# First-layer V product for windows after the first: a runtime branch on PE between full-width and half-width matmuls

A Trainium2 kernel in Tile, reviewed for correctness before it was run.

## The reference

~~~python
import numpy as np
import jax
import jax.numpy as jnp
def _softmax(x, axis=-1):
    return jax.nn.softmax(x, axis=axis)
def _gelu(x):
    return jax.nn.gelu(x, approximate=True)
def _silu(x):
    return jax.nn.silu(x)
def _sigmoid(x):
    return jax.nn.sigmoid(x)
def _layernorm(x, axis=-1, eps=1e-05):
    m = jnp.mean(x, axis=axis, keepdims=True)
    v = jnp.var(x, axis=axis, keepdims=True)
    return (x - m) / jnp.sqrt(v + eps)
def _scatter_add(tgt, idx, src, axis=0):
    return tgt.at[idx].add(src)
def _segment_sum(src, seg, n):
    return jax.ops.segment_sum(src, seg, n)
kernel_name = 'mk_cond_resid_d1_seqx_r2_6b83ad'
def setup_inputs(seed: int=0):
    np.random.seed(seed)
    _w = jnp.asarray
    def _rec_inputs():
        import jax
        import jax.numpy as jnp
        _rk = jax.random.key(seed)
        x = 7.22e-05 + 1 * jax.random.normal(jax.random.fold_in(_rk, 1), (16, 512, 512), jnp.float32)
        _lenS = 512 - jax.random.randint(jax.random.fold_in(_rk, 7), (16,), 0, max(1, 512 // 4) + 1, jnp.int32)
        _lenS2 = 512 - jax.random.randint(jax.random.fold_in(_rk, 8), (16,), 0, max(1, 512 // 4) + 1, jnp.int32)
        itok_BxS_0_999 = jax.random.randint(jax.random.fold_in(_rk, 11), (16, 512), 0, 500, jnp.int32)
        itok_BxS_0_4 = jax.random.randint(jax.random.fold_in(_rk, 12), (16, 512), 0, 5, jnp.int32)
        cond_512 = 0.00199304 + 1.00034 * jax.random.normal(jax.random.fold_in(_rk, 14), (16, 256), jnp.float32)
        cond_64 = 0.0990542 + 1.04422 * jax.random.normal(jax.random.fold_in(_rk, 15), (16, 64), jnp.float32)
        fside_Bx32_0 = -0.136436 + 0.990155 * jax.random.normal(jax.random.fold_in(_rk, 16), (16, 32), jnp.float32)
        _validS = jnp.arange(512)[None, :] < _lenS[:, None]
        _validS2 = jnp.arange(512)[None, :] < _lenS2[:, None]
        _causal = jnp.tril(jnp.ones((512, 512), dtype=bool))
        mask_BxS_ik0 = jnp.where(jnp.broadcast_to(_validS[:, :], (16, 512)), 0, 1).astype(jnp.int32)
        return (x, itok_BxS_0_999, itok_BxS_0_4, cond_512, cond_64, fside_Bx32_0, mask_BxS_ik0)
    x, itok_BxS_0_999, itok_BxS_0_4, cond_512, cond_64, fside_Bx32_0, mask_BxS_ik0 = _rec_inputs()
    def _L0_cond_setup():
        import jax, jax.numpy as jnp
        import numpy as np
        EPS = 1e-05
        def _ln(x, g, b):
            m = jnp.mean(x, axis=-1, keepdims=True)
            v = jnp.mean((x - m) ** 2, axis=-1, keepdims=True)
            return (x - m) * jax.lax.rsqrt(v + EPS) * g + b
        def _mlp_ln(s, W1, b1, W2, b2, g, b):
            h = jax.nn.silu(s @ W1 + b1) @ W2 + b2
            return _ln(h, g, b)
        key = jax.random.key(seed)
        B, S, D = (4, 1024, 512)
        MEM, NOI, RES = (256, 64, 32)
        ks = jax.random.split(key, 40)
        ki = iter(range(40))
        def nrm(shape, scale=0.02):
            return jax.random.normal(ks[next(ki)], shape, jnp.float32) * scale
        def gamma(shape):
            return jnp.ones(shape, jnp.float32) + nrm(shape)
        inp = {'x': jax.random.normal(ks[next(ki)], (B, S, D), jnp.float32), 'pathway_ids': jax.random.randint(ks[next(ki)], (B, S), 0, 500), 'compartment_ids': jax.random.randint(ks[next(ki)], (B, S), 0, 5), 'time_steps': jax.random.randint(ks[next(ki)], (B, S), 0, 5), 'scale_type': jax.random.randint(ks[next(ki)], (B, S), 0, 3), 'memory_state': jax.random.normal(ks[next(ki)], (B, MEM), jnp.float32), 'noise_state': jax.random.normal(ks[next(ki)], (B, NOI), jnp.float32), 'resource_state': jax.random.normal(ks[next(ki)], (B, RES), jnp.float32), 'pw_g': gamma((500, D)), 'pw_b': nrm((500, D)), 'cp_g': gamma((5, D)), 'cp_b': nrm((5, D)), 'tm_g': gamma((5, D)), 'tm_b': nrm((5, D)), 'ms_g': gamma((3, D)), 'ms_b': nrm((3, D)), 'mem_W1': nrm((MEM, D)), 'mem_b1': jnp.zeros((D,)), 'mem_W2': nrm((D, D)), 'mem_b2': jnp.zeros((D,)), 'mem_g': gamma((D,)), 'mem_be': jnp.zeros((D,)), 'noi_W1': nrm((NOI, D)), 'noi_b1': jnp.zeros((D,)), 'noi_W2': nrm((D, D)), 'noi_b2': jnp.zeros((D,)), 'noi_g': gamma((D,)), 'noi_be': jnp.zeros((D,)), 'res_W1': nrm((RES, D)), 'res_b1': jnp.zeros((D,)), 'res_W2': nrm((D, D)), 'res_b2': jnp.zeros((D,)), 'res_g': gamma((D,)), 'res_be': jnp.zeros((D,)), 'int_W1': nrm((6 * D, D)), 'int_b1': jnp.zeros((D,)), 'int_W2': nrm((D, D)), 'int_b2': jnp.zeros((D,)), 'int_g': gamma((D,)), 'int_be': jnp.zeros((D,)), 'aw': jnp.ones((6,), jnp.float32) / 6.0}
        return inp
    _L0_cond_all = _L0_cond_setup()
    _L0_cond_in = {k: v for k, v in _L0_cond_all.items() if k in ('pw_g', 'pw_b', 'cp_g', 'cp_b', 'tm_g', 'tm_b', 'ms_g', 'ms_b', 'mem_W1', 'mem_b1', 'mem_W2', 'mem_b2', 'mem_g', 'mem_be', 'noi_W1', 'noi_b1', 'noi_W2', 'noi_b2', 'noi_g', 'noi_be', 'res_W1', 'res_b1', 'res_W2', 'res_b2', 'res_g', 'res_be', 'int_W1', 'int_b1', 'int_W2', 'int_b2', 'int_g', 'int_be', 'aw')}
    del _L0_cond_all
    return {'x': x, 'itok_BxS_0_999': itok_BxS_0_999, 'itok_BxS_0_4': itok_BxS_0_4, 'cond_512': cond_512, 'cond_64': cond_64, 'fside_Bx32_0': fside_Bx32_0, 'mask_BxS_ik0': mask_BxS_ik0, 'L0_cond_pw_g': _L0_cond_in['pw_g'], 'L0_cond_pw_b': _L0_cond_in['pw_b'], 'L0_cond_cp_g': _L0_cond_in['cp_g'], 'L0_cond_cp_b': _L0_cond_in['cp_b'], 'L0_cond_tm_g': _L0_cond_in['tm_g'], 'L0_cond_tm_b': _L0_cond_in['tm_b'], 'L0_cond_ms_g': _L0_cond_in['ms_g'], 'L0_cond_ms_b': _L0_cond_in['ms_b'], 'L0_cond_mem_W1': _L0_cond_in['mem_W1'], 'L0_cond_mem_b1': _L0_cond_in['mem_b1'], 'L0_cond_mem_W2': _L0_cond_in['mem_W2'], 'L0_cond_mem_b2': _L0_cond_in['mem_b2'], 'L0_cond_mem_g': _L0_cond_in['mem_g'], 'L0_cond_mem_be': _L0_cond_in['mem_be'], 'L0_cond_noi_W1': _L0_cond_in['noi_W1'], 'L0_cond_noi_b1': _L0_cond_in['noi_b1'], 'L0_cond_noi_W2': _L0_cond_in['noi_W2'], 'L0_cond_noi_b2': _L0_cond_in['noi_b2'], 'L0_cond_noi_g': _L0_cond_in['noi_g'], 'L0_cond_noi_be': _L0_cond_in['noi_be'], 'L0_cond_res_W1': _L0_cond_in['res_W1'], 'L0_cond_res_b1': _L0_cond_in['res_b1'], 'L0_cond_res_W2': _L0_cond_in['res_W2'], 'L0_cond_res_b2': _L0_cond_in['res_b2'], 'L0_cond_res_g': _L0_cond_in['res_g'], 'L0_cond_res_be': _L0_cond_in['res_be'], 'L0_cond_int_W1': _L0_cond_in['int_W1'], 'L0_cond_int_b1': _L0_cond_in['int_b1'], 'L0_cond_int_W2': _L0_cond_in['int_W2'], 'L0_cond_int_b2': _L0_cond_in['int_b2'], 'L0_cond_int_g': _L0_cond_in['int_g'], 'L0_cond_int_be': _L0_cond_in['int_be'], 'L0_cond_aw': _L0_cond_in['aw']}
def reference(x, itok_BxS_0_999, itok_BxS_0_4, cond_512, cond_64, fside_Bx32_0, mask_BxS_ik0, L0_cond_pw_g, L0_cond_pw_b, L0_cond_cp_g, L0_cond_cp_b, L0_cond_tm_g, L0_cond_tm_b, L0_cond_ms_g, L0_cond_ms_b, L0_cond_mem_W1, L0_cond_mem_b1, L0_cond_mem_W2, L0_cond_mem_b2, L0_cond_mem_g, L0_cond_mem_be, L0_cond_noi_W1, L0_cond_noi_b1, L0_cond_noi_W2, L0_cond_noi_b2, L0_cond_noi_g, L0_cond_noi_be, L0_cond_res_W1, L0_cond_res_b1, L0_cond_res_W2, L0_cond_res_b2, L0_cond_res_g, L0_cond_res_be, L0_cond_int_W1, L0_cond_int_b1, L0_cond_int_W2, L0_cond_int_b2, L0_cond_int_g, L0_cond_int_be, L0_cond_aw):
    import jax
    import jax.numpy as jnp
    def _L0_cond_ref(x, pathway_ids, compartment_ids, time_steps, scale_type, memory_state, noise_state, resource_state, pw_g, pw_b, cp_g, cp_b, tm_g, tm_b, ms_g, ms_b, mem_W1, mem_b1, mem_W2, mem_b2, mem_g, mem_be, noi_W1, noi_b1, noi_W2, noi_b2, noi_g, noi_be, res_W1, res_b1, res_W2, res_b2, res_g, res_be, int_W1, int_b1, int_W2, int_b2, int_g, int_be, aw):
        import jax, jax.numpy as jnp
        import numpy as np
        EPS = 1e-05
        def _ln(x, g, b):
            m = jnp.mean(x, axis=-1, keepdims=True)
            v = jnp.mean((x - m) ** 2, axis=-1, keepdims=True)
            return (x - m) * jax.lax.rsqrt(v + EPS) * g + b
        def _mlp_ln(s, W1, b1, W2, b2, g, b):
            h = jax.nn.silu(s @ W1 + b1) @ W2 + b2
            return _ln(h, g, b)
        h = _ln(x, pw_g[pathway_ids], pw_b[pathway_ids])
        h = _ln(h, cp_g[compartment_ids], cp_b[compartment_ids])
        t = _ln(x, tm_g[time_steps], tm_b[time_steps])
        m = x + _mlp_ln(memory_state, mem_W1, mem_b1, mem_W2, mem_b2, mem_g, mem_be)[:, None, :]
        n = x + _mlp_ln(noise_state, noi_W1, noi_b1, noi_W2, noi_b2, noi_g, noi_be)[:, None, :]
        r = x + _mlp_ln(resource_state, res_W1, res_b1, res_W2, res_b2, res_g, res_be)[:, None, :]
        s = _ln(x, ms_g[scale_type], ms_b[scale_type])
        w = jax.nn.softmax(aw)
        cat = jnp.concatenate([w[0] * h, w[1] * t, w[2] * m, w[3] * n, w[4] * r, w[5] * s], axis=-1)
        return _mlp_ln(cat, int_W1, int_b1, int_W2, int_b2, int_g, int_be)
    x = x + _L0_cond_ref(x, itok_BxS_0_999, itok_BxS_0_4, itok_BxS_0_4, mask_BxS_ik0, cond_512, cond_64, fside_Bx32_0, L0_cond_pw_g, L0_cond_pw_b, L0_cond_cp_g, L0_cond_cp_b, L0_cond_tm_g, L0_cond_tm_b, L0_cond_ms_g, L0_cond_ms_b, L0_cond_mem_W1, L0_cond_mem_b1, L0_cond_mem_W2, L0_cond_mem_b2, L0_cond_mem_g, L0_cond_mem_be, L0_cond_noi_W1, L0_cond_noi_b1, L0_cond_noi_W2, L0_cond_noi_b2, L0_cond_noi_g, L0_cond_noi_be, L0_cond_res_W1, L0_cond_res_b1, L0_cond_res_W2, L0_cond_res_b2, L0_cond_res_g, L0_cond_res_be, L0_cond_int_W1, L0_cond_int_b1, L0_cond_int_W2, L0_cond_int_b2, L0_cond_int_g, L0_cond_int_be, L0_cond_aw)
    return x
_drawn_inputs = setup_inputs
def setup_inputs(seed=0):
    import zlib
    import numpy as np
    out = dict(_drawn_inputs(seed))
    spreads = {'L0_cond_mem_b1': (0.0, 0.412),
     'L0_cond_mem_b2': (0.0, 0.1),
     'L0_cond_mem_be': (0.0, 0.8),
     'L0_cond_noi_b1': (0.0, 0.314),
     'L0_cond_noi_b2': (0.0, 0.1),
     'L0_cond_noi_be': (0.0, 0.703),
     'L0_cond_res_b1': (0.0, 0.378),
     'L0_cond_res_b2': (0.0, 0.1),
     'L0_cond_res_be': (0.0, 0.708),
     'L0_cond_int_b1': (0.0, 0.1),
     'L0_cond_int_b2': (0.0, 0.1),
     'L0_cond_int_be': (0.0, 0.1),
     'L0_cond_aw': (0.1666666716337204, 0.6)}
    factors = {'L0_cond_pw_g': 8.0,
     'L0_cond_pw_b': 8.0,
     'L0_cond_cp_g': 8.0,
     'L0_cond_cp_b': 8.0,
     'L0_cond_tm_g': 8.0,
     'L0_cond_tm_b': 8.0,
     'L0_cond_ms_g': 8.0,
     'L0_cond_ms_b': 8.0,
     'L0_cond_mem_g': 8.0,
     'L0_cond_noi_g': 8.0,
     'L0_cond_res_g': 8.0,
     'L0_cond_int_g': 4.424}
    for name, (base, spread) in spreads.items():
        noise = np.random.default_rng([zlib.crc32(name.encode()), seed]).standard_normal(out[name].shape)
        drawn = base * np.exp(spread * noise) if base else spread * noise
        out[name] = jnp.asarray(drawn.astype(out[name].dtype))
    for name, factor in factors.items():
        out[name] = (out[name] * factor).astype(out[name].dtype)
    return out
~~~

## The kernel before

This version passed the check below.

Parts that the change does not touch are left out, as marked.

~~~python
from contextlib import ExitStack
import concourse.bass as bass
import concourse.tile as tile
from concourse import mybir
from concourse.ap import dram_disjoint_views
from concourse.masks import make_identity
from concourse._compat import with_exitstack
F32 = mybir.dt.float32
I32 = mybir.dt.int32
AF = mybir.ActivationFunctionType
ALU = mybir.AluOpType
AX = mybir.AxisListType
P = 128
EPS = 1e-5
ORDER = """
    dk sz cv wk.1.3 fg lw g4 wk.1.0 wk.1.1 cg h2.2 ax h2.1 dp h2.0 se pk wk.2.3 xs.0.0 lt lh lo he.1 he.2 fl.0
    xt.0.3 g5 tt xs.0.2 cw pwi g6 gh.0.0 he.0 scl xs.0.3 xs.0.1 fl.3 gc.0.0 xe.0 wk.1.2 xp.0 bx eh.2 xt.0.0 eh.0
    xt.0.2 eh.1 xt.0.1 by wm.4 xv.0.2 xv.0.0 xv.0.3 sp.0.1 va.0 wl.4 wk.2.2 kd wk.2.1 wk.2.0 cs f1.0.0 gt.0.3
    gt.0.2 gt.0.1 gt.0.0 cp gh.0.2 fs.0.0 fv.0.0 xm.0 cn f2.0.0 tk.0 nv.0.1 nv.0.2 tb ct vt.0.1 vt.0.2 fp.0.0
    gx.e0.0 ca nv.0.0 fl.2 xv.0.1 vv.0.2 vv.0.1 fn.0.0 dc nv.0.3 cm vt.0.3 xs.e0.0 do xa.0 f1.0.2 bd.0.1 fl.1
    ht.0.0 lX.0.0 cr gt.1.3 gx.e0.1 gx.e0.2 gt.1.0 gc.0.2 rp.0 rp.1 fs.0.2 gx.e0.3 wb xs.e0.1 xs.e0.2 gt.1.1
    gt.1.2 lX.0.1 vt.0.0 f2.0.2 fv.0.2 tk.1 xa.1 hv.0.0 xs.e0.3 xe.e0 gr.e0.0 gx.e1.2 gx.e1.0 gh.0.1 gx.e1.1
# ... lines 23 to 39 left out
WINDOW = """
# ... lines 41 to 55 left out
LAST = """
# ... lines 57 to 71 left out
def kernel_body(ctx: ExitStack, tc: tile.TileContext, a: dict, out: bass.AP):
    nc = tc.nc
    B, S, D = a["x"].shape
    NT = B * S
    NJ = S // P
    NC = D // P
    NW = NT // S
    Q = 4
    L = P // Q
    BY_DVE = (0,)
    NR5 = a["tm_bT"].shape[1]
    NR3 = a["ms_g"].shape[0]
    NR = NR5 + NR3
    NG = NR5 * NR3
# ... lines 86 to 88 left out
    const = ctx.enter_context(tc.tile_pool(name="const", bufs=1))
    catp = ctx.enter_context(tc.tile_pool(name="catp", bufs=1))
    gp = ctx.enter_context(tc.tile_pool(name="gp", bufs=2))
    xnp = ctx.enter_context(tc.tile_pool(name="xnp", bufs=2))
    small = ctx.enter_context(tc.tile_pool(name="small", bufs=4))
    ps = ctx.enter_context(tc.tile_pool(name="ps", bufs=8, space=bass.MemoryType.PSUM))
    dram = ctx.enter_context(tc.tile_pool(name="dram", bufs=1, space=bass.MemoryType.DRAM))
    cp_rows = dram.tile([NR5, D], F32, name="cp_rows")
    NB = NG - 1
    NH = P // 2
    NT_ = -(-NB * NH // P)
    NE = 1 + NT_
    rows_1 = dram.tile([NB1 + P, D], F32, name="rows_1")
    ND5 = NR5 * NR5
    ND = ND5 + NR3 * NR3
    diff_rows = dram.tile([ND, D], F32, name="diff_rows")
    rows_2 = dram.tile([NB1 + NT_ * P, D], F32, name="rows_2")
    in_order = dram.tile([NT, 1], F32, name="in_order")
    wx_ = const.tile([P, NC, D], F32, name="wx_")
    wh_ = const.tile([P, NC, D], F32, name="wh_")
    w2 = const.tile([P, NC, D], F32, name="w2")
    wt = const.tile([P, NC, D], F32, name="wt")
    ws = const.tile([P, NC, D], F32, name="ws")
    vs = [const.tile([P, NC, D], F32, name=f"vs{k}") for k in range(2)]
    sct = const.tile([P, NC, Q, NW], F32, name="sct")
    scs = const.tile([P, NC, Q, NW], F32, name="scs")
    xbs = [const.tile([P, NJ, D], F32, name=f"xbs{k}") for k in range(3)]
    yb = const.tile([P, NJ, D], F32, name="yb")
    cats = {blk: const.tile([P, Q, NC, P], F32, name="cat" + blk) for blk in "XHVZ"}
    blocks = const.tile([P, 7, D // 2], F32, name="rows")
    rows = blocks[:, :6].rearrange("p (v k) n -> p v (k n)", k=2)
    ident = const.tile([P, P], F32, name="ident")
    make_identity(nc, ident)
    mhalf = const.tile([P, NJ], F32, name="mhalf")
    nc.gpsimd.memset(mhalf, -0.5)
    tok = const.tile([P, NJ, NW], I32, name="tok")
    i_pw = const.tile([P, NJ, NW], I32, name="i_pw")
    i_cp = const.tile([P, NJ, NW], I32, name="i_cp")
    i_add = const.tile([P, Q, NW], I32, name="i_add")
    some = const.tile([P, 8], I32, name="some")
    new_v = const.tile([P, NW, Q], I32, name="new_v")
    junk = const.tile([P, D], mybir.dt.bfloat16, name="junk")
# ... lines 131 to 133 left out
    def stats(mv, k, src, p, tag):
        st = small.tile([P, 6], F32, tag="st", name="st" + tag, bufs=1)
        nc.vector.bn_stats(st[:p], src)
        nc.vector.bn_aggr(mv[:p, k, :2], st[:p])
    def inv_std(mv, n, p, tag):
        ve = small.tile([P, n], F32, tag="ve" + tag, name="ve" + tag)
        nc.vector.tensor_scalar_add(ve[:p], mv[:p, :, 1], EPS)
        rs = small.tile([P, n], F32, tag="rs" + tag, name="rs" + tag)
        nc.gpsimd.tensor_tensor(rs[:p], ve[:p], mhalf[:p, :n], ALU.pow)
        return rs
    def neg_mean(mv, rs, n, tag):
        nm = small.tile([P, n], F32, tag="nm" + tag, name="nm" + tag)
        nc.vector.scalar_tensor_tensor(nm, mv[:, :, 0], -1.0, rs, ALU.mult, ALU.mult)
        return nm
    def rot_tile(blk, name):
        return catp.tile([P, Q, NC, NJ, L], F32, tag=f"rot{blk}", name=name)
# ... lines 150 to 161 left out
    def gather_x(st, js=range(NJ)):
        t, w = st["tok"]
        for j in js:
            if "n" in st:
                with tc.If(at_["some", 3][int(st["w"][1]) * Q + j] > 0):
                    gather(st["xb"][:, j, :], x_rows, t[:, j, w : w + 1])
            else:
                gather(st["xb"][:, j, :], x_rows, t[:, j, w : w + 1])
    def gather_h(st, j):
        w = st["w"]
        pw = gp.tile([P, 2 * D], F32, tag="pw", name=f"pw{w}_{j}")
        gather(pw, a["pw"], i_pw[:, j, w : w + 1])
        st["g", j] = pw
    def gather_c(st, j):
        w = st["w"]
        st["cp", j] = cp = gp.tile([P, D], F32, tag="cp", name=f"cp{w}_{j}")
        gather(cp, cp_rows[:, :], i_cp[:, j, w : w + 1])
    def v_of(st, g):
        st["v", g] = vs[g % 2]
        return vs[g % 2]
    def changes(st, engine):
        _, st["new", engine] = nc.values_load_multi_w_load_instructions(
            new_v[0:1, st["w"], :], engines=[engine], min_val=0, max_val=1,
            skip_runtime_bounds_check_because="a comparison's result")
    def if_new(st, g, engine, part):
        if st["w"] == 0 and g < 2:
            part()
        else:
            with tc.If(st["new", engine][g] > 0):
                part()
    def s_part(st, g):
        w, v = st["w"], v_of(st, g)
        def part():
            for c in range(NC):
                nc.scalar.activation(v[:, c], ws[:, c], AF.Identity, scale=scs[:, c, g, w : w + 1])
        if_new(st, g, mybir.EngineType.Activation, part)
    def build(st, g):
        w, v = st["w"], v_of(st, g)
        def part():
            for c in range(NC):
                nc.vector.scalar_tensor_tensor(v[:, c], wt[:, c], sct[:, c, g, w : w + 1], v[:, c], ALU.mult, ALU.add)
        if_new(st, g, mybir.EngineType.DVE, part)
    def gather_add(st, g):
        w = st["w"]
        st["add", g] = t = gp.tile([P, D], F32, tag="add", name=f"add{w}_{g}", bufs=4)
        gather(t, rows_2[:, :], i_add[:, g, w : w + 1])
    def x_sums(st, j):
        if st["w"] in BY_DVE:
            if "sums" not in st:
                st["sums"] = small.tile([P, 3, NJ], F32, tag="sums", name="sums")
            st["mv"] = st["sums"].rearrange("p v j -> p j v")
            stats(st["mv"], j, st["xb"][:, j, :], P, "x")
            return
        if "sums" not in st:
            st["sums"] = small.tile([P, 3, NJ], F32, tag="sums", name="sums")
            if "n" in st:
                nc.vector.memset(st["sums"], 0.0)
        if "n" in st:
            with tc.If(at_["some", 2][int(st["w"][1]) * Q + j] > 0):
                sums_of_row(st["sums"], j, st["xb"][:, j, :])
            return
        sums_of_row(st["sums"], j, st["xb"][:, j, :])
    def x_var(st):
        st["ve"] = small.tile([P, NJ], F32, tag="vea", name="vea")
        if st["w"] in BY_DVE:
            nc.vector.tensor_scalar_add(st["ve"], st["mv"][:, :, 1], EPS)
            return
        nc.vector.tensor_scalar(st["ve"], st["sums"][:, 2], 1.0 / D, EPS, ALU.mult, ALU.add)
    def x_pow(st):
        st["rs"] = small.tile([P, NJ], F32, tag="rsx", name="rsx")
        nc.gpsimd.tensor_tensor(st["rs"], st["ve"], mhalf, ALU.pow)
    def x_std(st):
        x_var(st)
        x_pow(st)
    def x_mean(st):
        st["nm"] = small.tile([P, NJ], F32, tag="nmx", name="nmx")
        if st["w"] in BY_DVE:
            nc.vector.scalar_tensor_tensor(st["nm"], st["mv"][:, :, 0], -1.0, st["rs"], ALU.mult, ALU.mult)
            return
        nc.vector.tensor_mul(st["nm"], st["sums"][:, 1], st["rs"])
    def norm(st, j, tag):
        t = xnp.tile([P, D], F32, tag=tag, name=f"{tag}{st['w']}_{j}")
        def part():
            nc.scalar.activation(t, st["xb"][:, j, :], AF.Identity, bias=st["nm"][:, j : j + 1],
                                 scale=st["rs"][:, j : j + 1])
        if "n" in st:
            with tc.If(at_["some", 2][int(st["w"][1]) * Q + j] > 0):
                part()
        else:
            part()
        return t
    def turn_to(st, rot, blk, j, src):
        if rot not in st:
            st[rot] = rot_tile(blk, f"{rot}{st['w']}")
        turn(st[rot], j, src)
    def turn_x(st, j):
        turn_to(st, "rX", "X", j, st["xb"][:, j, :])
    def norm_v(st, j):
        st["xm", j] = norm(st, j, "xm")
    def turn_v(st, j, blk="V"):
        turn_to(st, "rV", blk, j, st.pop(("xm", j)))
    def front_1(st, j):
        pw = st["g", j]
        h = pw[:, :D]
        if st["w"] in BY_DVE:
            nc.vector.scalar_tensor_tensor(h, st["xb"][:, j, :], st["mv"][:, j, :1], h, ALU.subtract, ALU.mult)
        else:
            nc.vector.scalar_tensor_tensor(h, st["xb"][:, j, :], st["sums"][:, 1, j : j + 1], h, ALU.add, ALU.mult)
        nc.vector.scalar_tensor_tensor(h, h, st["rs"][:, j : j + 1], pw[:, D:], ALU.mult, ALU.add)
    def sums_of_row(sums, k, x):
        nc.scalar.activation(junk, x, AF.Identity, accum_out=sums[:, 0, k : k + 1])
        nc.scalar.mul(sums[:, 1, k : k + 1], sums[:, 0, k : k + 1], -1.0 / D)
        nc.scalar.activation(junk, x, AF.Square, bias=sums[:, 1, k : k + 1], accum_out=sums[:, 2, k : k + 1])
    def front_sums(st, j):
        if st["w"] in BY_DVE:
            sums = small.tile([P, 3, 1], F32, tag="sumsh", name="sumsh")
            st["mv", j] = mv = sums.rearrange("p v j -> p j v")
            stats(mv, 0, st["g", j][:, :D], P, "h")
            return
        st["sh", j] = sums = small.tile([P, 3, 1], F32, tag="sumsh", name="sumsh")
        sums_of_row(sums, 0, st["g", j][:, :D])
    def front_var(st, j):
        st["ve", j] = small.tile([P, 1], F32, tag="veh", name="veh")
        if st["w"] in BY_DVE:
            nc.vector.tensor_scalar_add(st["ve", j], st["mv", j][:, 0, 1:2], EPS)
            return
        nc.vector.tensor_scalar(st["ve", j], st["sh", j][:, 2], 1.0 / D, EPS, ALU.mult, ALU.add)
    def front_pow(st, j):
        st["rs", j] = rs = small.tile([P, 1], F32, tag="rsh", name="rsh")
        nc.gpsimd.tensor_tensor(rs, st.pop(("ve", j)), mhalf[:, :1], ALU.pow)
    def front_norm(st, j):
        pw = st["g", j]
        nc.scalar.mul(pw[:, :D], pw[:, :D], st.pop(("rs", j)))
    def front_less(st, j):
        pw, cp = st["g", j], st.pop(("cp", j))
        if st["w"] in BY_DVE:
            nc.vector.scalar_tensor_tensor(pw[:, :D], pw[:, :D], st["mv", j][:, 0, :1], cp, ALU.subtract, ALU.mult)
            return
        nc.vector.scalar_tensor_tensor(pw[:, :D], pw[:, :D], st["sh", j][:, 1], cp, ALU.add, ALU.mult)
    def turn_h(st, j):
        pw = st.pop(("g", j))
        turn_to(st, "rH", "H", j, pw[:, :D])
    def shift_x(st, j):
        nc.gpsimd.tensor_add(st["xb"][:, j, :], st["xb"][:, j, :], rows[:, 2, :])
    def psum(name):
        return ps.tile([P, D], F32, tag="p", name=name)
    def layer1(st, blk, g):
        first, last = ("X", "H") if st["w"] == 0 else ("V", None)
        if blk == first and ("p1", g) not in st:
            st["p1", g] = psum(f"p1_{st['w']}_{g}")
        m = {"X": wx_, "V": st.get(("v", g)), "H": wh_}[blk]
        order = range(NC)[:: -1 if blk == "V" else 1]
        for c in order:
            nc.tensor.matmul(st["p1", g], st["c" + blk][:, g, c, :], m[:, c, :],
                             start=(blk == first and c == order[0]), stop=(blk == last and c == order[-1]),
                             skip_group_check=st["w"] > 0)
    def awake(kind, at, n):
        st, key = (at_, ("pe", at[0])) if kind == "ex" else (sts[at[0]], ("p1" if kind[0] == "l" else "u", at[1]))
        if key not in st:
            st[key] = psum("awake_" + "_".join([kind, *map(str, at)]))
        nc.tensor.matmul(st[key], wt[:, n % NC, :P], wt[:, n % NC], start=True, stop=True, skip_group_check=True)
    def half_sums():
        H = D // 2
        t = at_["late"].tile([P, 3, NC, H], F32, name="wt1")
        b11, b12, b21, b22 = [m[:, :, k * H : (k + 1) * H] for m in (wx_, wh_) for k in range(2)]
        nc.vector.tensor_sub(t[:, 2], b22, b12)
        nc.vector.tensor_sub(b12, b12, b11)
        nc.vector.tensor_sub(t[:, 1], b22, b12)
        nc.vector.tensor_sub(t[:, 0], b21, t[:, 1])
        at_["half1"] = {1: b11, 2: b21, 3: b22, 4: t[:, 0], 5: b12, 6: t[:, 1], 7: t[:, 2]}
    def token_sum(st, k, p):
        x, h = st["cX"], st["cH"]
        if "ss" not in st:
            st["ss"] = catp.tile([P, 2, 2, NC, P], F32, tag="rotH", name=f"ss{st['w']}")
        a11, a12, a21, a22 = x[:, 2 * p], h[:, 2 * p], x[:, 2 * p + 1], h[:, 2 * p + 1]
        s1, s2 = st["ss"][:, p, 0], st["ss"][:, p, 1]
        if k == 1:
            nc.vector.tensor_add(s1, a21, a22)
        elif k == 2:
            nc.vector.tensor_sub(s2, s1, a11)
        elif k == 3:
            nc.vector.tensor_sub(a21, a11, a21)
        else:
            nc.vector.tensor_sub(a12, a12, s2)
    def half_product(st, p, k):
        a, b, H = 2 * p, 2 * p + 1, D // 2
        if k == 1 and ("u", p) not in st:
            st["u", p] = psum(f"u{st['w']}_{p}")
        left = {1: ("cX", a), 2: ("cH", a), 3: ("cH", a), 4: ("cH", b), 5: 0, 6: 1, 7: ("cX", b)}[k]
        m = st["ss"][:, p, left] if isinstance(left, int) else st[left[0]][:, left[1]]
        home = {1: ("u", p, 0), 6: ("u", p, 0), 7: ("u", p, 0), 5: ("u", p, 1), 2: ("p1", a, 0), 3: ("p1", a, 1),
                4: ("p1", b, 0)}[k]
        dst = st[home[:2]][:, home[2] * H : (home[2] + 1) * H]
        for c in range(NC):
            nc.tensor.matmul(dst, m[:, c], at_["half1"][k][:, c], start=(k == 1 and c == 0), stop=(c == NC - 1),
                             skip_group_check=True)
    def half_out(st, kind, p):
        H = D // 2
        a, b = [st.get(("add", 2 * p + k)) for k in range(2)]
        u, v = [st["u", p][:, k * H : (k + 1) * H] for k in range(2)]
        if kind == "1":
            nc.vector.tensor_add(a[:, :H], a[:, :H], u)
        elif kind == "2":
            nc.vector.tensor_add(a[:, H:], a[:, H:], u)
        elif kind == "5":
            nc.vector.tensor_add(a[:, H:], a[:, H:], v)
            nc.vector.tensor_add(b[:, H:], b[:, H:], v)
        else:
            bb = b.rearrange("p (k n) -> p k n", k=2)
            nc.vector.tensor_add(bb, bb, u.unsqueeze(1).to_broadcast([P, 2, H]))
    def hidden_add(st, g):
        nc.vector.tensor_add(st["add", g], st["p1", g], st["add", g])
    def hidden_silu(st, g):
        nc.scalar.activation(st["add", g], st["add", g], AF.Silu)
    def hidden(st, g):
        hidden_add(st, g)
        hidden_silu(st, g)
    def turn_z(st, g, blk="Z"):
        turn_to(st, "rZ", blk, g, st["add", g])
    def layer2(st, j):
        st["p2", j] = p2 = psum(f"p2_{st['w']}_{j}")
        for c in range(NC):
            nc.tensor.matmul(p2, st["cZ"][:, j, c, :], w2[:, c, :], start=(c == 0), stop=(c == NC - 1))
    def weight_sums():
        H = D // 2
        w2t = at_["late"].tile([P, 3, 2, H], F32, name="w2t")
        b11, b21 = w2[:, :2, :H], w2[:, 2:, :H]
        b12, b22 = w2[:, :2, H:], w2[:, 2:, H:]
        nc.vector.tensor_sub(w2t[:, 2], b22, b12)
        nc.vector.tensor_sub(b12, b12, b11)
        nc.vector.tensor_sub(w2t[:, 1], b22, b12)
        nc.vector.tensor_sub(w2t[:, 0], b21, w2t[:, 1])
        at_["half"] = {1: b11, 2: b21, 3: b22, 4: w2t[:, 0], 5: b12, 6: w2t[:, 1], 7: w2t[:, 2]}
    def weights_back():
        nc.gpsimd.tensor_add(w2[:, :2, D // 2 :], w2[:, :2, D // 2 :], w2[:, :2, : D // 2])
        nc.gpsimd.tensor_add(blocks[:, 1], blocks[:, 1], blocks[:, 0])
    def bias_parts():
        H = D // 2
        nc.gpsimd.memset(blocks[:, 6], 0.0)
        nc.vector.tensor_sub(blocks[:, 1], blocks[:, 1], blocks[:, 0])
    def clear_sums(st, i):
        if st["w"] == 0:
            st["pq", i] = psum(f"pq0_{i // 2}{'ab'[i % 2]}").rearrange("p (k n) -> p k n", k=2)
            zero = blocks[:, 6].bitcast(mybir.dt.bfloat16)
            nc.tensor.matmul(st["pq", i].rearrange("p k n -> p (k n)"), zero[:, :P], zero, start=True, stop=True,
                             skip_group_check=True)
    def put_bias(st, i):
        if st["w"]:
            st["pq", i] = psum(f"pq{st['w']}_{i // 2}{'ab'[i % 2]}").rearrange("p (k n) -> p k n", k=2)
        nc.scalar.copy(st["pq", i], blocks[:, 1::5] if i % 2 else blocks[:, 0::6])
    def z_sums(st, i):
        p, op = divmod(i, 4)
        if p == 1 and "zs" not in st:
            st["zs"] = catp.tile([P, 3, 2, P], F32, tag="rotZ", name=f"zs{st['w']}")
        a11, a12, a21, a22 = [st["cZ"][:, 2 * p + r, 2 * k : 2 * k + 2, :] for r in range(2) for k in range(2)]
        if p == 0:
            s4, s3, s2 = [yb[:, 2:, :].rearrange("p j (k c t) -> p (j k) c t", k=2, c=2)[:, k] for k in (1, 2, 3)]
        else:
            s2, s3, s4 = [st["zs"][:, k] for k in range(3)]
        if op == 0:
            nc.gpsimd.tensor_sub(s3, a11, a21)
        elif op == 1:
            nc.gpsimd.tensor_add(a21, a21, a22)
        elif op == 2:
            nc.gpsimd.tensor_sub(s2, a21, a11)
        else:
            nc.gpsimd.tensor_sub(s4, a12, s2)
        st["zp", p] = {1: a11, 2: a12, 3: s4, 4: a22, 5: a21, 6: s2, 7: s3}
    def seventh(st, p, k):
# ... lines 431 to 433 left out
        for c in range(2):
            nc.tensor.matmul(st["pq", 2 * p + i][:, half], st["zp", p][k][:, c], at_["half"][k][:, c], start=False,
                             stop=(c == 1), skip_group_check=True)
    def y_halves(st, p):
        y = yb[:, 2 * p : 2 * p + 2, :].rearrange("p j (k n) -> p (j k) n", k=2)
        return y, st.get(("pq", 2 * p)), st.get(("pq", 2 * p + 1))
    def keep_first(st, i):
        y, ab, ed = y_halves(st, i // 2)
# ... lines 442 to 460 left out
    def clear_eps():
        at_["eps"] = small.tile([P, 1], F32, tag="eps", name="eps", bufs=1)
        nc.vector.memset(at_["eps"], EPS)
    def end_scale(st, j):
        st["yg", j] = gp.tile([P, D], F32, tag="cp", name=f"yg{st['w']}_{j}")
        nc.vector.tensor_mul(st["yg", j], yb[:, j, :], rows[:, 1, :])
    def end_std(st, j):
        st["sd", j] = small.tile([P, 2], F32, tag="sd", name="sd", bufs=4)
        nc.scalar.activation(st["sd", j][:, :1], st["ssy"][:, j : j + 1], AF.Sqrt, bias=at_["eps"], scale=1.0 / D)
    def first_root():
        t = small.tile([P, 1], F32, tag="sd", name="root_of_eps", bufs=4)
# ... lines 472 to 483 left out
    def last_sum(st, j):
        if "ssy" not in st:
            st["ssy"] = small.tile([P, NJ], F32, tag="ssy", name="ssy", bufs=2)
# ... lines 487 to 490 left out
    def last_var(st, lo=0, hi=NJ):
        st["vey", lo] = ve = small.tile([P, NJ], F32, tag="vey", name="vey")[:, lo:hi]
        nc.vector.tensor_scalar(ve, st["ssy"][:, lo:hi], 1.0 / D, EPS, ALU.mult, ALU.add)
    def last_pow(st, lo=0, hi=NJ):
        if "rsy" not in st:
            st["rsy"] = small.tile([P, NJ], F32, tag="rsy", name="rsy")
# ... lines 497 to 510 left out
    prep = prep_stack.enter_context(tc.tile_pool(name="prep", bufs=1))
    NQ = B * NJ
    PW = (a["pw"].shape[0] - 1).bit_length()
    def by_place(t):
        return t.rearrange("p (b w a) -> p a b w", b=2, a=2)
    def flat_cat(blk, name):
        return cats[blk].rearrange("p g c t -> p g (c t)")
    def flat_rot(blk, name):
        return rot_tile(blk, name).rearrange("p q c j t -> p q (c j t)")
    def w1_block(k):
        return a["int_W1"][k * D : (k + 1) * D].rearrange("(c p) n -> p c n", p=P)
    rooms = [[f(blk, name).rearrange("p q f -> p (q f)"), 0]
             for f, blk, name in ((flat_rot, "Z", "room0"), (flat_cat, "Z", "room1"), (flat_rot, "X", "room2"))]
    def scratch(k, *shape):
# ... lines 525 to 530 left out
        names = "abc"[: len(shape)]
        return t if len(shape) == 1 else t.rearrange(f"p ({' '.join(names)}) -> p {' '.join(names)}",
                                                     **dict(zip(names, shape)))
    idx = prep.tile([P, 3, NQ], I32, name="idx")
# ... lines 535 to 537 left out
    aw = prep.tile([P, 6], F32, name="aw")
    nc.scalar.dma_start(aw, a["aw"].partition_broadcast(P))
    tg = gp.tile([P, D], F32, tag="cp", name="tg")[:NR]
# ... lines 541 to 544 left out
    for nm in ("mem", "noi", "res"):
# ... lines 546 to 548 left out
        t = prep.tile([kk, n, B], F32, name="stT" + nm)
# ... lines 550 to 555 left out
    b1c = prep.tile([P, 4, NC], F32, name="b1c")
# ... lines 557 to 565 left out
    def iota(t, pattern, base=0, step=0):
        nc.gpsimd.iota(t, pattern, base=base, channel_multiplier=step, allow_small_or_imprecise_dtypes=True)
        return t
    i_row = iota(prep.tile([P, 1], F32, name="i_row"), [[0, 1]], step=1)
    i_col = iota(scratch(1, P), [[1, P]])
    i_grp = prep.tile([P, NG], F32, name="i_grp")
# ... lines 572 to 575 left out
    PLACES = [[P, 2], [NT // 2, 2], [2 * P, NW]]
# ... lines 577 to 580 left out
    i_rows = i_row, iota(prep.tile([P, 1], F32, name="i_row5"), [[0, 1]], base=-NR5, step=1)
    i_q = iota(scratch(0, NQ), [[1, NQ]])
    w_m = prep.tile([P, 1], F32, name="w_m")
    w_c = prep.tile([P, 1], F32, name="w_c")
# ... lines 585 to 588 left out
    turns = prep.tile([P, 1], F32, name="turns")
# ... lines 590 to 598 left out
    up = prep.tile([P, NG + 1], F32, name="up")
    nc.gpsimd.memset(up[:, :1], 0.0)
    tokf = prep.tile([P, NE], F32, name="tokf")
    nc.gpsimd.memset(tokf, 0.0)
    i_ext = prep.tile([P, NE], F32, name="i_ext")
# ... lines 604 to 610 left out
    picks = prep.tile([P, 2, ND], F32, name="picks")[:NR]
# ... lines 612 to 614 left out
    w_d = prep.tile([P, 1], F32, name="w_d")[:ND]
# ... lines 616 to 620 left out
    inq = prep.tile([P, 1], F32, name="inq")
# ... lines 622 to 640 left out
    grp = prep.tile([P, 1, NQ], F32, name="grp")
# ... lines 642 to 646 left out
    mx = prep.tile([P, 1], F32, name="mx")
    nc.vector.tensor_reduce(mx, aw, AX.X, ALU.max)
    nmx = prep.tile([P, 1], F32, name="nmx")
    nc.vector.tensor_scalar_mul(nmx, mx, -1.0)
    ex = prep.tile([P, 6], F32, name="ex")
# ... lines 652 to 655 left out
    pc = ps.tile([P, NG], F32, tag="p", name="pc")
# ... lines 657 to 663 left out
    sm = prep.tile([P, 1], F32, name="sm")
    nc.vector.tensor_reduce(sm, ex, AX.X, ALU.add)
    rsm = prep.tile([P, 1], F32, name="rsm")
    nc.vector.reciprocal(rsm, sm)
    wx = prep.tile([P, 6], F32, name="wx")
    nc.vector.tensor_scalar_mul(wx, ex, rsm)
    nc.vector.scalar_tensor_tensor(vals, vals, float(1 << PW), idx[:, 2, :], ALU.mult, ALU.add)
    begs = prep.tile([P, 4 + NB], F32, name="begs")
# ... lines 672 to 677 left out
    pos = prep.tile([P, NQ], F32, name="pos")
# ... lines 679 to 684 left out
    ph = ps.tile([P, 3, NC, B], F32, tag="p", name="ph")
# ... lines 686 to 693 left out
    pi = prep.tile([P, NQ], I32, name="pi")
    nc.vector.tensor_scalar_add(pi, pos, -1.0)
    rc = prep.tile([P, 2, NQ], I32, name="rc")
# ... lines 697 to 701 left out
    vr = gp.tile([P, D], F32, tag="cp", name="vr")[:9]
# ... lines 703 to 709 left out
    at_n = prep.tile([P, 3, Q, NW], F32, name="at_n")
    pn = ps.tile([P, P], F32, tag="p", name="pn")[: Q * NW]
    U = 8
    dist = scratch(0, 2, NQ)
    places = [m.rearrange("p c f -> p (c f)")[:, : U * (P + NQ)] for m in (*vs, xbs[2])]
    def one_hots(q0):
        k = q0 // U
        oh = places[k % 3]
        rows_, cols_ = [m.rearrange("p (u n) -> p u n", u=U) for m in (oh[:, : U * P], oh[:, U * P :])]
        m = U - 3 + (k % 3 == 2 or k == NQ // U - 1)
        nc.vector.tensor_tensor(rows_, i_col.unsqueeze(1).to_broadcast([P, U, P]),
                                prow[:, q0 : q0 + U].unsqueeze(2).to_broadcast([P, U, P]), ALU.is_equal)
# ... lines 722 to 733 left out
    bi = prep.tile([P, 3], I32, name="bi")[:NB]
    bf = prep.tile([P, 3], F32, name="bf")[:NB]
    rowed = scratch(1, P)[:NB]
    g0 = prep.tile([P, Q, NW], F32, name="g0")
# ... lines 738 to 740 left out
    past = [t.rearrange("p (v n) -> p v n", v=2)[:, v] for t in (prep.tile([P, 2 * NQ], F32, name="past")[:NB],) for v in range(2)]
    dd, nn, side, grp2, m2, c2, t2 = [prep.tile([P, 2], F32, name=n)[:NB]
                                      for n in ("dd", "nn", "side", "grp2", "m2", "c2", "t2")]
    n_b, off, differ = [prep.tile([P, 1], F32, name=n)[:NB] for n in ("n_b", "off", "differ")]
    of_seg = prep.tile([P, 4], F32, name="of_seg")[:NB]
    steps = prep.tile([P, 4], F32, name="steps")[:NB]
    of_s = prep.tile([P, 4], F32, name="of_s")[:NB]
    in_main = prep.tile([P, NB], F32, name="in_main")[:NB]
    total = prep.tile([P, 1], F32, name="total")
# ... lines 750 to 828 left out
    def tile_pairs():
        pt = ps.tile([P, 2, Q * NW], F32, tag="p", name="ptp")
        for v, w in enumerate((wcs, wms)):
            nc.tensor.matmul(pt[:NR, v], w[:, :NR], middle, start=True, stop=True)
        p0 = ps.tile([P, Q, NW], F32, tag="p", name="p0")
        nc.tensor.matmul(p0.rearrange("p g w -> p (g w)"), ones[:NB], middle, start=True, stop=True)
        return pt, p0
    def tile_pairs_out(pt, p0):
        for v in range(2):
# ... lines 838 to 840 left out
    def row_pairs():
        pgc = ps.tile([P, 2, Q * NW], F32, tag="p", name="pgc")
        for v, (w, row) in enumerate(((ones[:NB], rowed), (wcs, rowed_c))):
            nc.tensor.matmul(pgc[:, v], row, within, start=True, stop=False)
            nc.tensor.matmul(pgc[:, v], w, behind, start=False, stop=True)
        return (pgc,)
    def rest_rows():
        prr = ps.tile([P, Q * NW], F32, tag="p", name="prr")
# ... lines 849 to 870 left out
    pf = ps.tile([P, NJ, NW], F32, tag="p", name="pf")
# ... lines 872 to 879 left out
    both = prep.tile([P, NJ, NW], I32, name="both")
# ... lines 881 to 889 left out
    def shifted(src, n, bits, tag):
        i = prep.tile([P, n], I32, name="si" + tag)
        nc.vector.tensor_copy(i, src)
        nc.vector.tensor_scalar(i, i, bits, None, ALU.logical_shift_right)
        f = prep.tile([P, n], F32, name="sf" + tag)
        nc.vector.tensor_copy(f, i)
        return f
    i_x = prep.tile([P, 4, NE], I32, name="i_x")
    f_x = prep.tile([P, 4, NE], F32, name="f_x")
    e_x = prep.tile([P, NE, 4], F32, name="e_x")
    tok_x, diff_x, add_x, pos_x = [i_x[:, k] for k in range(4)]
    sel = prep.tile([P, L], F32, name="sel")
    ext = [{"w": f"e{e}", "xb": xbs[e], "tok": (tok_x[:, e * Q :].unsqueeze(2), 0), "n": min(Q, NE - e * Q)} for e in range(2)]
    gb = prep.tile([P, NC, 3, 3], F32, name="gb")
    NS = 3 * L
    hr = rb2[:NS]
    hTc = h1
    HB = NB1 // 2
    ev = prep.tile([P, 3, D], F32, name="ev")
    at_ = {}
    def of_rows():
        at_["pa"] = pa = ps.tile([P, 2, Q * NW], F32, tag="p", name="pa")
# ... lines 912 to 922 left out
    def of_begins():
        at_["pnx"] = pnx = ps.tile([P, NE, 4], F32, tag="p", name="pnx")
# ... lines 925 to 927 left out
    def extras_flags():
        two = prep.tile([P, 2], I32, name="two")[:1]
# ... lines 930 to 933 left out
    def extras_load(k):
        e = (mybir.EngineType.PE, mybir.EngineType.DVE, mybir.EngineType.Activation, mybir.EngineType.Pool)[k]
        _, at_["some", k] = nc.values_load_multi_w_load_instructions(
            some[0:1, :NE], engines=[e], min_val=0, max_val=2 * P,
            skip_runtime_bounds_check_because="a sum of two rows' places or a comparison's result")
    def begins():
        nc.scalar.copy(e_x, at_["pnx"])
    def kinds():
# ... lines 942 to 947 left out
        c = prep.tile([P, NB], F32, name="in_front")
# ... lines 949 to 954 left out
    def gather_token(e, j):
        k = e * Q + j
        with tc.If(at_["some", 3][k] > 0):
            gather(tokf[:, k : k + 1], in_order[:, :], pos_x[:, k : k + 1])
    def tokens_of(e):
# ... lines 960 to 972 left out
    def diff_picks():
# ... lines 974 to 976 left out
        dw = small.tile([P, 1], F32, tag="dw", name="dw", bufs=1)[:ND]
# ... lines 978 to 982 left out
    def diff_copy():
        at_["dr"] = gp.tile([P, D], F32, tag="add", name="dr", bufs=4)[:ND]
# ... lines 985 to 989 left out
    def flip(st, j, blk):
        at_["pt" + blk, j] = pt = ps.tile([P, NC, P], F32, tag="p", name=f"pt{blk}{j}")
# ... lines 992 to 1014 left out
    def tile_scales():
        at_["psc"] = psc = ps.tile([P, NC, 2, Q * NW], F32, tag="p", name="psc")
# ... lines 1017 to 1044 left out
    def cond_vecs():
        at_["pv"] = pv = ps.tile([P, NC, 3, 3], F32, tag="p", name="pv")
        for c in range(NC):
            nc.tensor.transpose(pv[:, c].rearrange("p s v -> p (s v)"), vr[:, c * P : (c + 1) * P], ident[:9, :9])
    def cond_stats():
        nc.vector.tensor_add(hr, at_["hs"][:NS], rb2[:NS])
        at_["mvc"] = mv = small.tile([P, 1, 2], F32, tag="mvc", name="mvc")
        stats(mv, 0, hr, NS, "c")
        at_["vec"] = small.tile([P, 1], F32, tag="vec", name="vec")
        nc.vector.tensor_scalar_add(at_["vec"][:NS], mv[:NS, :, 1], EPS)
    def cond_pow():
        at_["rsc"] = small.tile([P, 1], F32, tag="rsc", name="rsc")
# ... lines 1057 to 1062 left out
    def cond_turn():
        at_["pt"] = pt = ps.tile([P, NC, 3, L], F32, tag="p", name="pt")
# ... lines 1065 to 1076 left out
    def cond_rows():
        at_["br"] = gp.tile([P, D], F32, tag="add", name="br", bufs=4)
        nc.scalar.copy(at_["br"], at_["pb"])
    def pick_rows():
        at_["pick"] = pick = gp.tile([P, D], F32, tag="add", name="pick", bufs=4)[:, :NB1]
        last = small.tile([P, 1], F32, tag="last", name="last", bufs=1)
        nc.vector.tensor_scalar(last, inq, float(L - 1), None, ALU.is_equal)
        nc.vector.tensor_scalar(pick, of_batch, inq, last, ALU.is_equal, ALU.add)
        nc.vector.scalar_tensor_tensor(pick, of_c, inq, pick, ALU.is_equal, ALU.add)
        nc.vector.scalar_tensor_tensor(pick, of_m, inq, pick, ALU.is_equal, ALU.add)
# ... lines 1087 to 1089 left out
    def rows_copy(h):
        at_["rows", h] = gp.tile([P, D], F32, tag="add", name=f"rows{h}", bufs=4)[:HB]
# ... lines 1092 to 1095 left out
    def gather_diff(st, j):
        k = int(st["w"][1]) * Q + j
        st["r", j] = r = gp.tile([P, D], F32, tag="cp", name=f"pr{st['w']}_{j}")
        with tc.If(at_["some", 3][k] > 0):
            gather(r, diff_rows[:, :], diff_x[:, k : k + 1])
    def by_diff(st, j):
        r = st["r", j]
        with tc.If(at_["some", 1][int(st["w"][1]) * Q + j] > 0):
            nc.vector.tensor_mul(r, st.pop(("xm", j)), r)
    def flip_extra(k):
        at_["px", k] = pt = ps.tile([P, NC, P], F32, tag="p", name=f"px{k}")
        r = ext[k // Q].pop(("r", k % Q))
        with tc.If(at_["some", 0][k] > 0):
            for c in range(NC):
                nc.tensor.transpose(pt[:, c], r[:, c * P : (c + 1) * P], ident)
    def flipped_extra(k):
        st = ext[k // Q]
        if "cE" not in st:
            st["cE"] = cats["ZX"[k // Q]]
        with tc.If(at_["some", 2][k] > 0):
            nc.scalar.copy(st["cE"][:, k % Q], at_["px", k])
    def extra(k):
        if ("pe", k) not in at_:
            at_["pe", k] = psum(f"pe{k}")
        pe = at_["pe", k]
        with tc.If(at_["some", 0][k] > 0):
            for c in range(NC):
                nc.tensor.matmul(pe, ext[k // Q]["cE"][:, k % Q, c, :], (wt if k else ws)[:, c, :],
                                 start=(c == 0), stop=(c == NC - 1))
    def extra_add(k):
        at_["adde", k] = gp.tile([P, D], F32, tag="add", name=f"adde{k}", bufs=4)
        gather(at_["adde", k], rows_1[: NB1 + (P if k else 0), :], add_x[:, k : k + 1])
    def extra_end(k):
        with tc.If(at_["some", 1][k] > 0):
            nc.vector.tensor_add(at_["adde", k], at_["pe", k], at_["adde", k])
    def extra_out(k):
        to, at = (rows_1, 0) if k == 0 else (rows_2, k - 1)
        nc.sync.dma_start(to[NB1 + at * P : NB1 + (at + 1) * P, :], at_["adde", k])
    def add_rows():
        b_n = shifted(at_n[:, 0].rearrange("p g w -> p (g w)"), Q * NW, S.bit_length() - 1 + PW, "b")
        com = prep.tile([P, Q * NW], F32, name="com")
# ... lines 1137 to 1142 left out
    def w2_means(c):
        if "w2m" not in at_:
            at_["w2m"] = small.tile([P, 2, NC + 1], F32, tag="w2m", name="w2m", bufs=1)
# ... lines 1146 to 1153 left out
    def of(w):
        return ext[int(w[1])] if w[0] == "e" else sts[int(w)]
    def home(w, blk):
        if blk == "Z" and int(w) == NW - 1:
            return "V"
        return blk
    pieces = {
        "rp1": rows_past, "rp2": rest_rows, "g4": segment_rows, "g5": segment_steps, "g6": list_steps,
# ... lines 1162 to 1182 left out
    }
    for_window = {"va": lambda st: changes(st, mybir.EngineType.Activation),
                  "vd": lambda st: changes(st, mybir.EngineType.DVE), "xe": x_var, "xp": x_pow, "xm": x_mean, "lv": last_var, "lp": last_pow}
    def piece(name):
        kind, *at = name.split(".")
# ... lines 1188 to 1204 left out
    FROM = {"o": -2, "p": -1, "c": 0, "n": 1, "m": 2}
    def run(names, w=None):
        for name in names.split():
            kind, *at = name.split(".")
            if w is not None and at and at[0] in FROM:
                v = w + FROM[at[0]]
                if not 0 <= v < NW:
# ... lines 1212 to 1220 left out
    at_["late"] = ctx.enter_context(tc.tile_pool(name="late", bufs=1))
# ... lines 1222 to 1226 left out
def kernel(**inputs):
    import numpy as np
    import concourse.bacc as bacc
    from concourse.bass_utils import run_bass_kernel_spmd
    v = {k.removeprefix("L0_cond_"): np.asarray(t) for k, t in inputs.items()}
    B, S, D = v["x"].shape
    NJ = S // P
    def cols(t):
        return t.reshape(B, P, NJ).transpose(1, 0, 2).reshape(P, B * NJ)
    def rows(t):
        return t.reshape(B, P, NJ).transpose(0, 2, 1).reshape(B, S)
    lay = {
        "x": v["x"],
# ... lines 1240 to 1262 left out
    for name, t in lay.items():
        t = np.ascontiguousarray(t)
        arrays[f"in_{name}"] = t
        aps[name] = nc.dram_tensor(f"in_{name}", t.shape, mybir.dt.from_np(t.dtype), kind="ExternalInput").ap()
    out = nc.dram_tensor("out_0", (B, S, D), F32, kind="ExternalOutput").ap()
    with tile.TileContext(nc) as tc:
        kernel_body(tc, aps, out)
    r = run_bass_kernel_spmd(nc, [arrays], core_ids=[0])
    return r.results[0]["out_0"]
~~~

## The change

For every window after the first, the V part of layer 1 now asks at run time whether the scaled weight block of its tile group was rebuilt. A rebuilt block is multiplied as before in 512-column matmuls. A block carried over from earlier tiles is multiplied in two 256-column halves per contraction chunk, into the same PSUM tile. The PE loads the four flags of a window once, with the same helper that ScalarE and VectorE use for these flags.

~~~diff
--- before.py
+++ after.py
@@ -310,12 +310,29 @@
         if blk == first and ("p1", g) not in st:
             st["p1", g] = psum(f"p1_{st['w']}_{g}")
         m = {"X": wx_, "V": st.get(("v", g)), "H": wh_}[blk]
         order = range(NC)[:: -1 if blk == "V" else 1]
-        for c in order:
-            nc.tensor.matmul(st["p1", g], st["c" + blk][:, g, c, :], m[:, c, :],
-                             start=(blk == first and c == order[0]), stop=(blk == last and c == order[-1]),
-                             skip_group_check=st["w"] > 0)
+        def whole():
+            for c in order:
+                nc.tensor.matmul(st["p1", g], st["c" + blk][:, g, c, :], m[:, c, :],
+                                 start=(blk == first and c == order[0]), stop=(blk == last and c == order[-1]),
+                                 skip_group_check=st["w"] > 0)
+        def halves():
+            for c in order:
+                for h in range(2):
+                    nc.tensor.matmul(st["p1", g][:, h * 256 : (h + 1) * 256], st["c" + blk][:, g, c, :],
+                                     m[:, c, h * 256 : (h + 1) * 256],
+                                     start=(blk == first and c == order[0]), stop=(blk == last and c == order[-1]),
+                                     skip_group_check=st["w"] > 0)
+        if blk != "V" or st["w"] == 0:
+            whole()
+            return
+        if g == 1:
+            changes(st, mybir.EngineType.PE)
+        with tc.If(st["new", mybir.EngineType.PE][g] > 0) as cmp:
+            whole()
+        with cmp.Else():
+            halves()
     def awake(kind, at, n):
         st, key = (at_, ("pe", at[0])) if kind == "ex" else (sts[at[0]], ("p1" if kind[0] == "l" else "u", at[1]))
         if key not in st:
             st[key] = psum("awake_" + "_".join([kind, *map(str, at)]))
~~~

## The check

The check is the build for the chip, then a run in the instruction-level simulator with its race detector on. The run must end, and the outputs must be finite and agree with the reference within bounds. The ways it can end:

A. it passes
B. a data race: two accesses to the same memory (SBUF, PSUM or DRAM) that nothing orders, a PSUM bank conflict among them
C. a semaphore race: a wait that different increments can meet, or an increment or clear that is not ordered with a wait and can change what the wait sees
D. deadlock or hang: instructions wait on each other for ever, whether the build finds the cycle, the simulator stops, or the run times out
E. NaN or inf turns up in an output or on the way
F. wrong values: finite, but they differ from the reference by more than the check allows
G. a read of memory that was never written or still holds another tile's data, or an access out of bounds
H. the build refuses the kernel: no space, an operand or instruction that the hardware rules do not allow, or a check of the builder such as low-precision accumulation
I. the chip stops the program with an error

## The review, before the run

**PSUM accumulation in `halves()` (least trusted).** For `st["w"] > 0`, `first` is `"V"`, so `start=(blk == first and c == order[0])` holds for every matmul of the first chunk. In `whole()` that is one matmul. In `halves()` the `h` loop lies inside the `c` loop, so it is two matmuls, both into the one bank of `st["p1", g]`, a [128, 512] fp32 tile of 2 KiB.

The Trainium skill's page on PSUM says that a start matmul clears the written bits of the whole 2 KiB bank in the quadrants it writes, not only those of its own columns. A later matmul without start overwrites where the bit is clear. For V, `order` is 3, 2, 1, 0, which gives this trace:

- c=3, h=0, start: the bank's bits are cleared, columns 0–255 get chunk 3 and their bits are set.
- c=3, h=1, start: the bank's bits are cleared again, columns 0–255 included. Columns 256–511 get chunk 3.
- c=2, h=0, no start: bits 0–255 are clear, so chunk 2 replaces chunk 3.
- c=2, h=1, no start: bits are set, so it adds correctly.
- c=1 and c=0 add in both halves.

Columns 0–255 therefore end with chunks 2+1+0 and lack chunk 3, a quarter of the contraction. Columns 256–511 are right. `skip_group_check=st["w"] > 0` is true here, so the simulator's group check says nothing.

**Does the simulator follow this rule?** The passing version depends on it. `half_product` starts only at `k == 1 and c == 0`, on the left half of `u`. It then writes the right half at k=5 with no start. Earlier tiles in that PSUM slot may already have set all bits of that bank. The k=5 product is correct only if the left-half start clears the right half's bits too.

**Is the Else branch taken?** `new_v` is a 0/1 comparison result. There are 8192 tokens, hence 64 tiles of 128. Time step has five values and `mask_BxS_ik0` is 0 or 1, so about ten pairs occur. With two `vs` buffers, each pair change causes at most about two rebuilds, roughly 20 in total. Of the 60 V calls in windows 1–15, about 40 would run `halves()`.

**Size of the error.** The tm and ms gains are scaled by 8 and int_W1 has spread 0.02. With softmax weights near 1/6, each of the two terms in V contributes about 0.6 per hidden column. Losing 128 of 512 inputs removes about 0.3 from each, roughly 0.4 together, against a pre-activation of order 1. Half the hidden columns of most tiles are affected. The final layer norm does not hide that, so the outputs are finite and clearly off.

**NaN or stale reads.** The overwritten columns hold finite partial sums. All 512 columns are written in either branch before `half_product` adds and `hidden_add` reads. No column stays unwritten.

**Shapes and operands.** `m[:, c, h*256:(h+1)*256]` and the output slice are both [128, 256]. D is 512, both operands are fp32, and the output stays in one bank.

**Flags.** `changes(st, mybir.EngineType.PE)` runs only at `g == 1`, so the window order must issue V for group 1 first. `WINDOW` is left out. `sp.0.1` precedes `va.0` in `ORDER`, which fits that order. Otherwise a missing key would stop the build. The new PE load repeats the pattern of `extras_load(0)` and of the other engines' `changes`.

**Control flow and slots.** `cmp.Else()` directly follows its `If`. A PSUM tile first written inside a PE `If` already exists in `extra`. The eight PSUM slots and their order of first use are unchanged. Some deadlock risk remains, because an `If` body is scheduled as one unit.

**Races.** Both branches run on PE alone, and Tile derives the waits on `cV`, `vs` and `p1`. Each branch touches the same tiles as before, so no new cross-engine pair appears in the branches.

**Window 0** takes `whole()` unchanged.

Chances: A 3%, B 1%, C 1%, D 3%, E 1%, F 85%, G 1%, H 4%, I 1%.

Forecast: F.

## The result

The version gave wrong values.

~~~text
output 0 (16, 512, 512): relative error 1.896e-01 (under 2e-2 is asked for); farthest at (11, 365, 121): -1.2387301921844482 for 5.147839546203613
~~~

## Why

The fault is the `start` argument inside `halves()`, together with the loop order around it:

`for c in order:` / `for h in range(2):` / `start=(blk == first and c == order[0])`

The condition names the chunk and not the half. For `st["w"] > 0`, `first` is `"V"`, so both matmuls of the first chunk carry a start. Both write the same tile `st["p1", g]`, which is [128, 512] fp32, or 2 KiB per partition: one PSUM bank.

The Trainium skill's page "PSUM — Partial Sum Buffer" says that a start clears the written bits of the whole bank in the quadrants written, not of its own columns only. A later matmul without a start overwrites where the bit is clear. With `order` equal to 3, 2, 1, 0 the events are:

- chunk 3, left half, start: all bits are cleared, then columns 0–255 hold chunk 3 with bits set;
- chunk 3, right half, start: all bits are cleared again; columns 256–511 hold chunk 3 with bits set, and columns 0–255 keep their data with bits clear;
- chunk 2, left half, no start: the bits are clear, so chunk 2 replaces chunk 3;
- chunk 2, right half, then chunks 1 and 0: all add as intended.

Columns 0–255 end as chunks 2+1+0, which lacks 128 of the 512 inputs. Columns 256–511 are complete. The left half then takes further products in `half_product` and goes on through `hidden_silu` and the second layer. That layer mixes hidden columns, so every output channel of such a token can be wrong. All values stay finite, and `skip_group_check=st["w"] > 0` keeps the simulator's group check quiet. What remains is the comparison: `relative error 1.896e-01 (under 2e-2 is asked for)`.

The rest of the change does not explain wrong values. `whole()` issues the same matmuls as the passing version. The two branches are meant to give one product, so even a wrong flag or a wrong index into `st["new", ...]` would not change a number if `halves()` were right. The passing version already leans on the bank-wide clear: `half_product` starts only at `k == 1 and c == 0`, on the left half of `u`, and fills the right half at k=5 without a start.

No repair is shown. The smallest one the evidence supports (not run) is a single start per bank:

`start=(blk == first and c == order[0] and h == 0)`

The left half's start clears the whole bank. The right half's first matmul then finds clear bits and overwrites, and all later ones add. By the rule above this would mend the sum itself and not merely silence the check.

Exchanging the two loops would not be a cure (not run). The left half would then be complete, but the right half's start would leave its bits clear. The k=2 and k=4 products, which `home` sends to columns 0–255 of `p1` without a start, would overwrite it.

The run does not show how many groups took the Else branch, nor which. The farthest element, (11, 365, 121), does not single out the left hidden columns, because output channels are mixed by `w2`. No run isolates `halves()`.

## On a chip

Yes, a chip would give the same kind of wrong result with no error raised. The Trainium skill's page "PSUM — Partial Sum Buffer" reports, measured on trn2, that a start clears the bits of the whole 2 KiB bank in the quadrants written and that the next matmul without one overwrites there. This kernel was not run on a chip.

## The review in hindsight

The review was right in both letter and cause. The deciding step was to write out the bit state after each of the first matmuls: "c=3, h=1, start: the bank's bits are cleared again, columns 0–255 included." It then asked whether the simulator follows that rule, using the passing version's `half_product` as evidence instead of assuming it. Noting that `skip_group_check` is true in these windows explained why the simulator's group check would not stop the kernel.

Several numbers in it remain estimates that the run does not confirm, among them about 40 calls through `halves()` and a loss of about 0.4 per hidden column. Given the clearing rule, the forecast rested on some calls taking that branch and on the loss passing the bound at the output.

It could have added one point on the flags: if `halves()` were right, both branches would compute one product, so a wrong flag alone could not produce wrong values. The missing-key question that it raised is a separate one.

## What to carry to other kernels

When a matmul is split by columns within one PSUM bank, count the starts per bank and quadrant, not per column range: a second start there, while another column range of the bank still has products to come, makes the next of those products overwrite instead of add. With the contraction loop outside and the column loop inside, a start that depends only on the contraction index wipes the bits of the columns written just before. Also check what is added to the bank later without a start, since finished columns whose bits were cleared will be overwritten. Where the group check is skipped, trace the bits by hand, because on the chip only a comparison with a reference shows the loss.
